# A change to a kernel

A Trainium2 kernel in raw Bass. Each change is traced through the code before it is run; then its result is given, and at the end why.

## The inputs

From the reference program:

~~~python
kernel_name = 'mk_adj_preln_d2_adj_256_10ca76'
~~~

The reference program's inputs, by name, type and shape:

~~~text
x: float32 [8, 2048, 256]
adj: int32 [2048, 2048]
L0_gnn_Wq: float32 [256, 256]
L0_gnn_bq: float32 [256]
L0_gnn_Wk: float32 [256, 256]
L0_gnn_bk: float32 [256]
L0_gnn_Wv: float32 [256, 256]
L0_gnn_bv: float32 [256]
L0_gnn_Wo: float32 [256, 256]
L0_gnn_bo: float32 [256]
L0_gnn_gamma: float32 [256]
L0_gnn_beta: float32 [256]
L1_gnn_W: float32 [4, 256, 64]
L1_gnn_a: float32 [4, 128]
~~~

## The kernel

This version passes the check below. Parts that the changes do not touch are left out, as marked.

~~~python
from contextlib import ExitStack
import concourse.bass as bass
from concourse import mybir
ALU = mybir.AluOpType
ACT = mybir.ActivationFunctionType
AX = mybir.AxisListType
F32 = mybir.dt.float32
F32R = mybir.dt.float32r
BF16 = mybir.dt.bfloat16
I32 = mybir.dt.int32
I8 = mybir.dt.int8
F8 = mybir.dt.float8e4
P = 128
F = 256
FH = F // P
N = 2048
NB = 8
H = 4
D = F // H
PAIRS = H // 2
BLK = N // P
TW = 512
T = N // TW
TB = TW // P
CHUNK = 256
KPC = CHUNK // P
CH = N // CHUNK
EPS = 1e-5
CLIP = 10.0
SCALE = D ** -0.5
CLIP_RAW = CLIP / SCALE
MAGIC = 1597463007.0
SPC = PAIRS * KPC
STEPS = CH * SPC
CPH = CH // 2
BSTEPS = T * STEPS
GPH = CPH * PAIRS
GROUPS = BSTEPS // KPC
NCONST = 10
ES = 8
SUMS = 3
NS = 13
K_AT = (1, 5, 9, 13)
GAP, GAPG = 18, 9
MASK_AT = 15
STATS_AT = (-32, -25, -18, -11)
H_AT = (-27, -20, -13, -6)
READ_AT, INV_AT, SPLIT_AT = 2, (2, 2, 3, 3), 4
PICKS = ((5, 1), (6, 0), (6, 1), (7, 1), (8, 0), (8, 1), (9, 1), (10, 1))
RES_AT, HB_AT = 1, 4
OUT_AT, STAT2_AT, AGGR2_AT, RSQRT2_AT = 11, 12, 14, (15, 15, 16, 17)
YN_AT, AFFINE_AT = (19, 21), 28
TAILG = GROUPS + AFFINE_AT + 2
XSTATS_AT, RSQRT_AT, TURN_AT = (6, 8, 22, 24), (54, 55, 56, 57), (58, 59, 60, 61)
def ln_moments(dve, link, mv, stats, eps_var, rows, n):
    for j in range(n):
        ins = dve.bn_stats(stats[:, j, :], rows(j))
    link(ins)
    dve.memset(eps_var, 0.0)
    for j in range(n):
        ins = dve.bn_aggr(mv[:, j, :], stats[:, j, :])
    link(ins)
def ln_rsqrt(dve, link, part, y, a, eps_var, mv):
    if part == 0:
        link(dve.tensor_scalar(eps_var, mv[:, :, 1], EPS, None, ALU.add))
        link(dve.tensor_scalar(y.bitcast(I32), eps_var.bitcast(I32), -0.5, MAGIC, ALU.mult, ALU.add))
    else:
        link(dve.scalar_tensor_tensor(out=a, in0=y, scalar=-0.5, in1=y, op0=ALU.mult, op1=ALU.mult))
        link(dve.tensor_tensor(a, a, eps_var, ALU.mult))
        link(dve.scalar_tensor_tensor(out=y, in0=a, scalar=1.5, in1=y, op0=ALU.add, op1=ALU.mult))
def rsqrt_steps(eng, link, part, y, a, eps_var, mv):
    if part == 0:
        link(eng.tensor_scalar(eps_var, mv[:, :, 1], EPS, None, ALU.add))
        link(eng.tensor_scalar(y.bitcast(I32), eps_var.bitcast(I32), -0.5, MAGIC, ALU.mult, ALU.add))
    else:
        link(eng.tensor_tensor(a, y, y, ALU.mult))
        link(eng.tensor_tensor(a, a, eps_var, ALU.mult))
        link(eng.tensor_scalar(a, a, -0.5, 1.5, ALU.mult, ALU.add))
        link(eng.tensor_tensor(y, y, a, ALU.mult))
def linker(dve, chain, before, part=None):
    count = [0 if part is None else 2 + (2 + 3 * (part - 1) if part else 0)]
    def link(ins):
        count[0] += 1
        ins.then_inc(chain, 1)
        dve.wait_ge(chain, before + count[0])
    return link
def layer0(nc, mask, x, adjT, wqT, wkT, wvT, woT, bq, bk, bv, bo, gamma, beta, x1, nb):
    with ExitStack() as ctx:
        def sb(name, shape, dt=F32):
            return ctx.enter_context(nc.sbuf_tensor(name, shape, dt))
        def ps(name, shape, dt=F32):
            return ctx.enter_context(nc.psum_tensor(name, shape, dt))
        def sem(name):
            return ctx.enter_context(nc.semaphore(name))
# ... lines 95 to 101 left out
        pick = sb("pick", [P, GPH, P], F32R)
# ... lines 103 to 106 left out
        v_sb = sb("v_sb", [P, BLK, F])
# ... lines 108 to 116 left out
        num = sb("num", [P, NS, TW])
        r_f = sb("r_f", [P, TW])
        r_s = sb("r_s", [P, TW], F32R)
        ctxT = sb("ctxT", [P, PAIRS, TW])
        xr = sb("xr", [P, 2, TB, F])
        hy = sb("hy", [P, 2, TB, F])
# ... lines 123 to 125 left out
        tmp2 = sb("tmp2", [P, TB])
        var2 = sb("var2", [P, TB])
        psS = ps("psS", [P, 2, 2, TW])
        psN = ps("psN", [P, PAIRS, TW])
        psD = ps("psD", [P, TW])
        psM = ps("psM", [P, TW])
        const_in = sem("const_in")
        adj_in = [sem(f"adj_in{i}") for i in range(2)]
        strip_in = [sem(f"strip_in{i}") for i in range(2)]
# ... lines 135 to 150 left out
        q_done = sem("q_done")
# ... lines 152 to 155 left out
        numcopy_done = sem("numcopy_done")
# ... lines 157 to 161 left out
        r_done = sem("r_done")
        bcast_done = sem("bcast_done")
        norm_done = sem("norm_done")
        ctx_done = sem("ctx_done")
# ... lines 166 to 169 left out
        y_done = sem("y_done")
# ... lines 171 to 178 left out
        STRIPS, LATE = BLK // 2, 10
        def strip_at(m):
            t, k = m // STRIPS + 1, m % STRIPS * 2
            return slice(k, k + 2), slice(t * TW, (t + 1) * TW)
        x_v = x.rearrange("b (t j p) f -> b t p j f", p=P, j=TB)
        x1_v = x1.rearrange("b (t j p) f -> b t p j f", p=P, j=TB)
        HALVES = 2 * T
        CTX = T * (2 * GPH - PAIRS)
        def ctx_until(g):
            i = g % (2 * GPH)
            return g // (2 * GPH) * (2 * GPH - PAIRS) + (i + 1 if i < PAIRS else i + 1 - PAIRS)
        SUMMED = GPH - PAIRS
        def sum_of(n):
            h, i = divmod(n, GPH)
            return h * SUMMED + i if i < SUMMED else None
        def place(s):
            return s % STEPS // SPC * KPC + s % KPC, s // KPC % PAIRS
        def half_at(k, off):
            h, r = divmod(k - off, GPH)
            return h - 1 if r == 0 and 1 <= h <= HALVES else None
        def tile_at(k, off):
            t, r = divmod(k - off, 2 * GPH)
            return t - 1 if r == 0 and 1 <= t <= T else None
        def picked(k, where):
            return [(half_at(k, off), i) for i, (off, at) in enumerate(PICKS)
                    if at == where and half_at(k, off) is not None]
        def alive(b, k):
            return [(b, k)] + ([(b - 1, k + GROUPS + GAPG)] if b and k + GROUPS + GAPG < TAILG else [])
        def groups_of(b):
            return range(GROUPS + GAPG if b + 1 < nb else TAILG)
        def turned(t):
            return psN if t else psS[:, 0]
        def turned_at(t):
            return K_AT[t - 1] + 1 if t else 0
        def tile_of(v, b, t):
            return v[b:b + 1, t:t + 1].rearrange("o q p j f -> (o q p) j f")
        block = ctx.enter_context(nc.Block())
        @block.sync
        def _(sp):
            def load_x(b, t):
                if b:
                    sp.wait_ge(tr_done, (b - 1) * T + t + 1)
                sp.dma_start(xin[:, t], tile_of(x_v, b, t)).then_inc(x_in[t], 16)
            def load_adjacency():
                for k in range(2):
                    sp.dma_start(stage[k], adj_v[:, 8 * k:8 * k + 8, 0:TW]).then_inc(adj_in[k], 16)
            def load_strip(m):
                if m >= 2:
                    sp.wait_ge(strip_done, m - 1)
                blocks, cols = strip_at(m)
                sp.dma_start(strip[m % 2], adj_v[:, blocks, cols]).then_inc(strip_in[m % 2], 16)
            def load_residual(b, t):
                n = b * T + t
                if n >= 2:
                    sp.wait_ge(o_done, n - 1)
                else:
                    sp.wait_ge(strip_done, (T - 1) * STRIPS)
                sp.dma_start(xr[:, n % 2], tile_of(x_v, b, t)).then_inc(xr_in[n % 2], 16)
            def store(b, t):
                n = b * T + t
                sp.wait_ge(o_done, n + 1)
                sp.dma_start(tile_of(x1_v, b, t), hy[:, n % 2]).then_inc(x1_out[n % 2], 16)
            load_x(0, 0)
            load_x(0, 1)
# ... lines 243 to 270 left out
        def _(pool):
            count = [0]
            def chain(ins):
                count[0] += 1
                ins.then_inc(pool_chain, 1)
                pool.wait_ge(pool_chain, count[0])
# ... lines 277 to 304 left out
            def convert_strip(m):
                blocks, cols = strip_at(m)
                pool.wait_ge(strip_in[m % 2], 16 * (m // 2 + 1))
                pool.tensor_scalar(mask[:, blocks, cols], strip[m % 2], 2 * CLIP_RAW, -CLIP_RAW, ALU.mult, ALU.add)\
                    .then_inc(strip_done, 1)
            def sum_blocks(b, g):
                n = b * GROUPS + g
                q = sum_of(n)
                if q is None:
                    return
                pool.wait_ge(exp_done, KPC * (n + 1))
                if q >= SUMS:
                    h, i = divmod(q - SUMS, SUMMED)
                    pool.wait_ge(sums_done, h * CPH + i // PAIRS + 1)
                pool.tensor_tensor(e_sum[:, q % SUMS], e_sb[:, KPC * n % ES], e_sb[:, (KPC * n + 1) % ES], ALU.add)\
                    .then_inc(esum_done, 1)
            def add_to_ctx(b, g):
                n, i, pair = b * GROUPS + g, g % (2 * GPH), g % PAIRS
                if i < PAIRS:
                    return
                pool.wait_ge(norm_done, n + 1)
                if i < 2 * PAIRS:
                    tile = b * T + g // (2 * GPH)
                    if tile:
                        pool.wait_ge(oproj_done, 2 * tile)
                    pool.tensor_tensor(ctxT[:, pair, :], num[:, (n - PAIRS) % NS, :], num[:, n % NS, :],
                                       ALU.add).then_inc(ctx_done, 1)
                else:
                    pool.wait_ge(ctx_done, b * CTX + ctx_until(g - PAIRS))
                    pool.tensor_tensor(ctxT[:, pair, :], ctxT[:, pair, :], num[:, n % NS, :], ALU.add)\
                        .then_inc(ctx_done, 1)
            def rsqrt_of(b, k):
                for part in range(4):
                    t = tile_at(k, RSQRT2_AT[part])
                    if t is not None:
                        if part == 0:
                            pool.wait_ge(mv2_done, b * T + t + 1)
                        rsqrt_steps(pool, chain, part, rs2[:, :], tmp2[:, :], var2[:, :], mv2)
                        if part == 3:
                            chain(pool.tensor_tensor(nmr2[:, :], mv2[:, :, 0], rs2[:, :], ALU.mult))
                            pool.tensor_scalar(nmr2[:, :], nmr2[:, :], -1.0, None, ALU.mult).then_inc(stats2_done, 1)
            def next_rsqrt(b, k):
                if k in RSQRT_AT:
                    part = RSQRT_AT.index(k)
                    if part == 0:
                        pool.wait_ge(x_mv_done, b)
                    rsqrt_steps(pool, chain, part, rs[:, b % 2, :], tmp[:, :], var[:, :], mv)
                    if part == 3:
                        chain(pool.tensor_tensor(nmr[:, b % 2, :], mv[:, :, 0], rs[:, b % 2, :], ALU.mult))
                        pool.tensor_scalar(nmr[:, b % 2, :], nmr[:, b % 2, :], -1.0, None, ALU.mult).then_inc(stats_done, 1)
            def affine(b, k):
                t = tile_at(k, HB_AT)
                if t is not None:
                    n = b * T + t
                    pool.wait_ge(hr_done, n + 1)
                    pool.tensor_tensor(hy[:, n % 2], hy[:, n % 2], b_o[:, None, :].to_broadcast([P, TB, F]),
                                       ALU.add).then_inc(hb_done, 1)
                t = tile_at(k, HB_AT + 1)
                if t is not None:
# ... lines 364 to 371 left out
                if t is not None:
                    n = b * T + t
                    pool.tensor_tensor(hy[:, n % 2], hy[:, n % 2], xr[:, n % 2], ALU.add).then_inc(o_done, 1)
            for m in range((T - 1) * STRIPS - LATE):
                convert_strip(m)
            for b in range(nb):
                for k in groups_of(b):
                    for bb, kk in alive(b, k):
                        for where in range(2):
                            for half, i in picked(kk - 1, where):
                                add_to_ctx(bb, half * GPH + i)
                    if 1 <= k <= GROUPS:
                        sum_blocks(b, k - 1)
                        if b == 0 and k <= LATE:
# ... lines 386 to 392 left out
        def _(act):
            def turn_h(b, t):
                act.wait_ge(stats_done, t + 1 if b == 0 else T + b)
                for j in range(TB):
                    n = TB * t + j
                    ins = act.activation(xin[:, t, j, :], xin[:, t, j, :], ACT.Relu,
                                         bias=nmr[:, b % 2, n:n + 1], scale=rs[:, b % 2, n:n + 1])
                ins.then_inc(h_done, 1)
            def prepare(b, v):
                for t in range(T):
                    if v == turned_at(t):
                        act.wait_ge(tr_done, b * T + t + 1)
                        act.activation(hT[:, t % 2, 0, :], turned(t)[:, 0, :], ACT.Copy).then_inc(hT_done[0], 1)
                    if v == K_AT[t] + 1:
                        for pair in range(PAIRS):
                            act.wait_ge(kproj_done, b * (T * PAIRS) + t * PAIRS + pair + 1)
                            act.activation(kT[:, pair, t * TW:(t + 1) * TW], psS[:, 1, pair, :], ACT.Identity,
                                           bias=b_k[:, pair:pair + 1]).then_inc(k_done, 1)
            def copy_numerators(b, g):
                n = b * GROUPS + g
                act.wait_ge(num_done, n + 1)
                if n >= NS:
                    o, p = divmod(n - NS, GROUPS)
                    act.wait_ge(ctx_done, o * CTX + ctx_until(p))
                act.activation(num[:, n % NS, :], psN[:, g % PAIRS, :], ACT.Copy).then_inc(numcopy_done, 1)
            def follow(b, k):
                half = half_at(k, READ_AT)
                if half is not None:
                    h = b * HALVES + half
                    act.wait_ge(sums_done, (h + 1) * CPH)
                    if h:
                        act.wait_ge(r_done, h)
                    act.activation(r_f[:, :], psD[:, :], ACT.Copy).then_inc(sums_read, 1)
                half = half_at(k, SPLIT_AT)
                if half is not None:
                    h = b * HALVES + half
                    act.wait_ge(inv_done, h + 1)
                    if h:
                        act.wait_ge(bcast_done, h * GPH)
                    act.activation(r_s[:, :], r_f[:, :], ACT.Copy).then_inc(inv_hi_done, 1)
                t = tile_at(k, RES_AT)
                if t is not None:
                    m = b * T + t
                    act.wait_ge(xr_in[m % 2], 16 * (m // 2 + 1))
                    if m >= 2:
                        act.wait_ge(x1_out[m % 2], 16 * (m // 2))
                    for j in range(TB):
                        n = TB * t + j
                        ins = act.activation(hy[:, m % 2, j, :], xr[:, m % 2, j, :], ACT.Relu,
                                             bias=nmr[:, b % 2, n:n + 1], scale=rs[:, b % 2, n:n + 1])
                    ins.then_inc(hr_done, 1)
                for i in range(2):
                    t = tile_at(k, YN_AT[i])
                    if t is not None:
                        n = b * T + t
                        act.wait_ge(stats2_done, n + 1)
                        for j in (2 * i, 2 * i + 1):
                            ins = act.activation(hy[:, n % 2, j, :], hy[:, n % 2, j, :], ACT.Identity,
                                                 bias=nmr2[:, j:j + 1], scale=rs2[:, j:j + 1])
                        if i:
                            ins.then_inc(yn_done, 1)
# ... lines 454 to 482 left out
        def _(dve):
            count, count2 = [0], [0]
            def link(ins):
                count[0] += 1
                ins.then_inc(ln_chain, 1)
                dve.wait_ge(ln_chain, count[0])
            def link2(ins):
                count2[0] += 1
                ins.then_inc(ln2_chain, 1)
                dve.wait_ge(ln2_chain, count2[0])
            def scale_means(b, blocks):
                dve.scalar_tensor_tensor(out=nmr[:, b % 2, blocks], in0=mv[:, blocks, 0], scalar=-1.0,
                                         in1=rs[:, b % 2, blocks], op0=ALU.mult, op1=ALU.mult)\
                   .then_inc(stats_done, 1)
            def first_norms(v):
                for t in range(T):
                    blocks = slice(TB * t, TB * t + TB)
                    if v == STATS_AT[t]:
                        dve.wait_ge(x_in[t], 16)
                        ln_moments(dve, link, mv[:, blocks], stats, var[:, blocks], lambda j: xin[:, t, j, :], TB)
                    part = v - STATS_AT[t] - 1
                    if 0 <= part < 4:
                        ln_rsqrt(dve, link, part, rs[:, 0, blocks], tmp[:, blocks], var[:, blocks], mv[:, blocks])
                    if part == 3:
                        scale_means(0, blocks)
# ... lines 508 to 522 left out
            def prepare(b, v):
                for t in range(T):
# ... lines 525 to 527 left out
                    if v == K_AT[t] + 2:
                        for pair in range(PAIRS):
                            dve.wait_ge(qproj_done, b * (T * PAIRS) + t * PAIRS + pair + 1)
                            dve.tensor_scalar(qT[:, pair, t * TW:(t + 1) * TW], psS[:, 0, pair, :],
                                              b_q[:, pair:pair + 1], None, ALU.add).then_inc(q_done, 1)
                    j = v - K_AT[t] - 3
                    if 0 <= j < TB // 2:
                        n = TB * t + 2 * j
                        dve.wait_ge(vproj_done, b * (BLK // 2) + n // 2 + 1)
                        dve.tensor_tensor(v_sb[:, n:n + 2, :],
                                          psS[:, 1, j, :].rearrange("p (a f) -> p a f", a=2),
                                          b_v[:, None, :].to_broadcast([P, 2, F]), ALU.add).then_inc(v_done, 1)
            def normalize(b, g):
                n = b * GROUPS + g
                dve.wait_ge(bcast_done, n + 1)
                dve.wait_ge(numcopy_done, n + 1)
                dve.tensor_tensor(num[:, n % NS, :], num[:, n % NS, :], psM[:, :], ALU.mult).then_inc(norm_done, 1)
            def take_output(b, k):
                for j in range(2):
                    t = tile_at(k, OUT_AT + 1 + j)
                    if t is not None:
                        n = b * T + t
                        dve.wait_ge(oproj_done, 2 * n + j + 1)
                        dve.wait_ge(hb_done, n + 1)
                        dve.tensor_tensor(hy[:, n % 2, 2 * j:2 * j + 2, :], psM[:, :].rearrange("p (a f) -> p a f", a=2),
                                          hy[:, n % 2, 2 * j:2 * j + 2, :], ALU.add).then_inc(y_done, 1)
            def clip(b, s):
                n, (kb, _) = b * BSTEPS + s, place(s)
                cols = slice(s // STEPS * TW, (s // STEPS + 1) * TW)
                if n >= ES:
                    dve.wait_ge(num_done, (n - ES) // KPC + 1)
                    q = sum_of((n - ES) // KPC)
                    if q is None:
                        dve.wait_ge(sums_done, (n - ES) // SPC + 1)
                    else:
                        dve.wait_ge(esum_done, q + 1)
                if b == 0 and s % STEPS == 0 and s:
                    dve.wait_ge(strip_done, s // STEPS * STRIPS)
                dve.wait_ge(scores_done, n + 1)
                dve.scalar_tensor_tensor(
                    out=e_sb[:, n % ES], in0=psS[:, s % 2], scalar=-CLIP_RAW,
                    in1=mask[:, kb, cols][:, None, :].to_broadcast([P, 2, TW]),
                    op0=ALU.max, op1=ALU.min).then_inc(clip_done, 1)
            def invert(b, k):
                for j in range(TB):
                    half = half_at(k, INV_AT[j])
                    if half is not None:
                        h = b * HALVES + half
                        cols = slice(j * P, (j + 1) * P)
                        if j == 0:
                            dve.wait_ge(sums_read, h + 1)
                        ins = dve.reciprocal(r_f[:, cols], r_f[:, cols])
                        if j == TB - 1:
                            ins.then_inc(inv_done, 1)
                half = half_at(k, SPLIT_AT)
                if half is not None:
                    h = b * HALVES + half
                    dve.wait_ge(inv_hi_done, h + 1)
                    dve.scalar_tensor_tensor(out=r_s[:, :], in0=r_s[:, :].bitcast(F32), scalar=lo_rows[:, 0:1],
                                             in1=r_f[:, :], op0=ALU.mult, op1=ALU.add).then_inc(r_done, 1)
            def norm_output(b, k):
                for i in range(2):
                    t = tile_at(k, STAT2_AT + i)
                    if t is not None:
                        n = b * T + t
                        dve.wait_ge(y_done, 2 * n + i + 1)
                        for j in (2 * i, 2 * i + 1):
                            ins = dve.bn_stats(st2[:, j, :], hy[:, n % 2, j, :])
                        link2(ins)
                t = tile_at(k, AGGR2_AT)
                if t is not None:
                    if b or t:
                        dve.wait_ge(yn_done, b * T + t)
                    for j in range(TB):
                        ins = dve.bn_aggr(mv2[:, j, :], st2[:, j, :])
                    ins.then_inc(mv2_done, 1)
            for v in range(-STEPS, GAP):
# ... lines 605 to 608 left out
                if v == MASK_AT:
                    dve.wait_ge(adj_in[0], 16)
                    dve.tensor_scalar(mask[:, 0:8, 0:TW], stage[0], 2 * CLIP_RAW, -CLIP_RAW,
                                      ALU.mult, ALU.add).then_inc(mask_done[0], 1)
            dve.wait_ge(consts_done, 1)
            dve.wait_ge(mask_done[0], 1)
            dve.wait_ge(mask_done[1], 1)
            for b in range(nb):
                for k in groups_of(b):
                    for bb, kk in alive(b, k):
                        take_output(bb, kk)
                        for half, i in picked(kk, 0):
                            normalize(bb, half * GPH + i)
                    if k < GROUPS:
                        clip(b, 2 * k)
                        clip(b, 2 * k + 1)
                    for bb, kk in alive(b, k):
                        for half, i in picked(kk, 1):
                            normalize(bb, half * GPH + i)
                        invert(bb, kk)
                        norm_output(bb, kk)
                    if b + 1 < nb:
# ... lines 631 to 634 left out
        def _(pe):
            def product(out, left, right):
                for c in range(FH):
                    ins = pe.matmul(out, left(c), right(c), start=c == 0, stop=c == FH - 1)
                return ins
            def turn(b, t, first):
                pe.wait_ge(h_done, b * T + t + 1)
                if t == 0 and not first:
                    pe.wait_ge(clip_done, b * BSTEPS - 1)
                if t == 1 and not first:
                    pe.wait_ge(numcopy_done, b * GROUPS)
                for c in range(FH):
                    for j in range(TB):
                        ins = pe.transpose(turned(t)[:, c, j * P:(j + 1) * P], xin[:, t, j, c * P:(c + 1) * P], ident[:, :])
                ins.then_inc(tr_done, 1)
            def prepare(b, v, first):
                n = b * (T * PAIRS)
                for t in range(T):
                    if v == K_AT[t]:
# ... lines 654 to 659 left out
                                pe.wait_ge(v_done, n + (t - 1) * PAIRS + pair + 1)
                            product(psS[:, 1, pair, :], lambda c: w_s[:, c, pair * P:(pair + 1) * P],
                                    lambda c: hT[:, t % 2, c, :]).then_inc(kproj_done, 1)
                        if t + 1 < T:
                            turn(b, t + 1, first)
                    if v == K_AT[t] + 1:
                        for pair in range(PAIRS):
                            if t:
                                pe.wait_ge(q_done, n + (t - 1) * PAIRS + pair + 1)
                            product(psS[:, 0, pair, :], lambda c: w_s[:, 2 * FH + c, pair * P:(pair + 1) * P],
                                    lambda c: hT[:, t % 2, c, :]).then_inc(qproj_done, 1)
                    j = v - K_AT[t] - 2
                    if 0 <= j < TB // 2:
                        pe.wait_ge(k_done, n + t * PAIRS + j + 1)
                        for a in range(2):
                            nodes = slice((2 * j + a) * P, (2 * j + a + 1) * P)
# ... lines 676 to 678 left out
            def scores(b, s):
                t, (kb, pair) = s // STEPS, place(s)
                if s >= 2:
                    pe.wait_ge(clip_done, b * BSTEPS + s - 1)
                if s == 0:
                    pe.wait_ge(k_done, (b + 1) * (T * PAIRS))
                    pe.wait_ge(q_done, (b + 1) * (T * PAIRS))
                if s == 1:
                    pe.wait_ge(v_done, (b + 1) * (BLK // 2))
                for i in range(2):
                    rows = slice(64 * i, 64 * i + 64)
                    ins = pe.matmul(psS[:, s % 2, i, :], kT[rows, pair, kb * P:(kb + 1) * P],
                                    qT[rows, pair, t * TW:(t + 1) * TW], start=True, stop=True)
                ins.then_inc(scores_done, 1)
            def numerators(b, g):
                for u in (2 * g, 2 * g + 1):
                    (kb, pair), n = place(u), b * BSTEPS + u
                    pe.wait_ge(exp_done, n + 1)
                    if u % KPC == 0 and g >= PAIRS:
                        pe.wait_ge(numcopy_done, b * GROUPS + g - 1)
                    for part in range(4):
                        i, col = part // 2, (2 * pair) * D + 32 * part
                        ins = pe.matmul(psN[32 * part:32 * part + 32, pair, :], v_sb[:, kb, col:col + 32],
                                        e_sb[:, n % ES, i, :], start=u % KPC == 0, stop=u % KPC == KPC - 1,
                                        skip_group_check=True)
                ins.then_inc(num_done, 1)
            def denominators(b, ch):
                c, n = ch % CPH, b * (GROUPS // PAIRS) + ch
                if c == 0 and n >= CPH:
                    pe.wait_ge(sums_read, n // CPH)
                q = sum_of(PAIRS * n)
                if q is None:
# ... lines 711 to 718 left out
                        ins = pe.matmul(psD[32 * hd:32 * hd + 32, :], hot[:, c, :], e_sum[:, (q + hd // 2) % SUMS, hd % 2, :],
                                        start=c == 0, stop=False, skip_group_check=True)
                ins.then_inc(sums_done, 1)
            def broadcast(b, half, i):
                h = b * HALVES + half
                if i == 0:
                    pe.wait_ge(r_done, h + 1)
                if i == 0 and h >= 2 and h % 2 == 0:
                    pe.wait_ge(y_done, h)
                elif h or i:
                    pe.wait_ge(norm_done, h * GPH + i)
                rows = slice(64 * (i % PAIRS), 64 * (i % PAIRS) + 64)
                pe.matmul(psM[:, :], pick[rows, i, :], r_s[rows, :], start=True, stop=True).then_inc(bcast_done, 1)
            def project(b, k):
                for j in range(2):
                    t = tile_at(k, OUT_AT + j)
                    if t is not None:
                        n = b * T + t
                        if j == 0:
                            pe.wait_ge(ctx_done, b * CTX + ctx_until(2 * GPH * (t + 1) - 1))
                        else:
                            pe.wait_ge(y_done, 2 * n + 1)
                        for a in range(2):
                            col = (2 * j + a) * P
                            for pair in range(PAIRS):
                                ins = pe.matmul(psM[:, a * F:(a + 1) * F], ctxT[:, pair, col:col + P],
                                                w_o[:, pair, :], start=pair == 0, stop=pair == PAIRS - 1)
                        ins.then_inc(oproj_done, 1)
            pe.wait_ge(ident_done, 1)
# ... lines 748 to 752 left out
            for b in range(nb):
                for k in groups_of(b):
                    if k == GROUPS and b + 1 < nb:
                        turn(b + 1, 0, False)
                    for bb, kk in alive(b, k):
                        for half, i in picked(kk, 0):
                            broadcast(bb, half, i)
                    if k < GROUPS:
                        scores(b, 2 * k)
                        scores(b, 2 * k + 1)
                    for bb, kk in alive(b, k):
                        for half, i in picked(kk, 1):
                            broadcast(bb, half, i)
                    if 1 <= k <= GROUPS:
                        numerators(b, k - 1)
                    if k % 2 and 3 <= k < GROUPS + 2 and sum_of(k - 3) is not None:
# ... lines 769 to 777 left out
XW = D + 1
PARTS = 3
KC = 4
KCH = BLK // KC
TT = 2
TH = T // TT
SW = TT * TW
SU = H * TH
U = SU * TT
SLOTS = U * KCH
RING = 2 * KCH
BANKS = 6
ALPHA = 0.2
SHIFT = 60.0
EDGE = 0x40
SIGN_LEAD = 10
MASK_LEAD = 8
LN0, LN_STEP = -8, 12
H_AT1, TR_AT1, HT_AT1, WH_AT1, COPY_AT1 = 1, 3, 5, (7, 11), (9, 13)
RS_W = 41
EJ_W = 42
EIT_W, EIC_W = 43, 44
CEN_W, EXP_W, XQV_W = 46, 47, 48
MULT_W = (48, 1, 14, 30)
HI_W = (51, 3, 18, 34)
REST_W = (52, 4, 19, 35)
MID_W = (54, 6, 21, 37)
LO_W = (55, 7, 22, 38)
ELU_W = tuple(SLOTS - 6 + KCH * t for t in range(T))
PREP_FROM = -20
def layer1(nc, mask, x1, w, a1, a2, out, nb):
    with ExitStack() as ctx:
        def sb(name, shape, dt=F32):
            return ctx.enter_context(nc.sbuf_tensor(name, shape, dt))
        def ps(name, shape, dt=F32):
            return ctx.enter_context(nc.psum_tensor(name, shape, dt))
        def sem(name):
            return ctx.enter_context(nc.semaphore(name))
        ei_d = nc.dram_tensor("ei_between", [nb, H, N], F32).ap()
        mx_d = nc.dram_tensor("max_between", [nb, P * H], F32).ap()
# ... lines 818 to 877 left out
        q_done = sem("q_done")
# ... lines 879 to 902 left out
        def tile_of(v, b, t):
            return v[b:b + 1, t:t + 1].rearrange("o q p j f -> (o q p) j f")
        FIRST, LAST = PREP_FROM - SLOTS, nb * SLOTS + 24
        def preparing(g):
            return [(b, g - SLOTS * (b - 1)) for b in range(nb) if PREP_FROM <= g - SLOTS * (b - 1) < SLOTS]
        def own(g):
            return [(b, g - SLOTS * b) for b in range(nb) if 0 <= g - SLOTS * b < SLOTS + 24]
        def weighed(g, at):
            found = [(b, 0, s - at[0]) for b, s in preparing(g)]
            found += [(b, hd, s - at[hd]) for b, s in own(g) for hd in range(1, H)]
            return [(b, hd, br) for b, hd, br in found if br in (0, 1)]
        def tile_at(g, at):
            return [(b, (s - LN0 - at) // LN_STEP) for b, s in preparing(g)
                    if 0 <= s - LN0 - at < T * LN_STEP and (s - LN0 - at) % LN_STEP == 0]
        block = ctx.enter_context(nc.Block())
        @block.sync
        def _(sp):
            def load_x(b, t):
                n = b * T + t
                if n >= 2:
                    sp.wait_ge(tr_done, n - 1)
                sp.dma_start(xin[:, t % 2], tile_of(x_v, b, t)).then_inc(x_in[t % 2], 16)
            def exchange_max(b):
                sp.wait_ge(mxp_done, b + 1)
                sp.dma_start(mx_d[b].rearrange("(p h) -> p h", h=H), mx_p[:, :]).then_inc(mx_out, 16)
                sp.wait_ge(mx_out, 16 * (b + 1))
                if b >= 1:
                    sp.wait_ge(d_done, b)
                sp.dma_start(mxB[:, :], mx_d[b].partition_broadcast(P)).then_inc(mx_in, 16)
            def store_ei(b):
                sp.wait_ge(eis_done, b + 1)
                for kb in range(BLK):
                    sp.dma_start(ei_d[b, :, kb * P:(kb + 1) * P], eiT[kb * H:(kb + 1) * H, :]).then_inc(ei_out, 16)
            def spread_ei(V):
                b, v = divmod(V, SU)
                sp.wait_ge(ei_out, 16 * BLK * (b + 1))
                if V >= 2:
                    sp.wait_ge(sign_done, KCH * (V - 1))
                sp.dma_start(eiB[:, V % 2, :], ei_d[b, v // TH, v % TH * SW:(v % TH + 1) * SW].partition_broadcast(P))\
                  .then_inc(ei_in[V % 2], 16)
            def load_xo(b, t):
                if b or t:
                    sp.wait_ge(fin_done, b * T + t)
                sp.dma_start(xo[:, :, :], tile_of(x_v, b, t)).then_inc(xo_in, 16)
            def store(b, t):
                sp.wait_ge(fin_done, b * T + t + 1)
                sp.dma_start(tile_of(out_v, b, t), o_sb[:, TB * t:TB * t + TB, :]).then_inc(out_done[t], 16)
# ... lines 950 to 972 left out
        def _(pool):
            def mix(UN):
                b, u = divmod(UN, U)
                hd, t = divmod(u, T)
                r, blocks = red[:, UN % 2], slice(TB * t, TB * t + TB)
                pool.wait_ge(red_done, UN * TB + TB)
                pool.wait_ge(q_done, b + 1)
                for br in range(2):
                    ins = pool.tensor_tensor(r[:, :, br, :], r[:, :, br, :],
                                             cq[:, b % 2, br, blocks, hd][:, :, None].to_broadcast([P, TB, XW]), ALU.mult)
                ins.then_inc(mix_chain, 1)
                pool.wait_ge(mix_chain, UN + 1)
                pool.tensor_tensor(r[:, :, 0, :], r[:, :, 0, :], r[:, :, 1, :], ALU.add).then_inc(mix_done, 1)
            def divide(UN):
                b, u = divmod(UN, U)
                hd, t = divmod(u, T)
                r, blocks = red[:, UN % 2], slice(TB * t, TB * t + TB)
                pool.wait_ge(rden_done, UN + 1)
                if hd == 0 and b:
                    pool.wait_ge(out_done[t], b * 16)
                pool.tensor_tensor(o_sb[:, blocks, hd * D:(hd + 1) * D], r[:, :, 0, 0:D],
                                   rden[:, UN % 2, :][:, :, None].to_broadcast([P, TB, D]), ALU.mult).then_inc(o_done, 1)
            def finish(b, t):
                rows = slice(TB * t, TB * t + TB)
                pool.wait_ge(elu_done, b * T + t + 1)
                pool.wait_ge(xo_in, 16 * (b * T + t + 1))
                pool.tensor_tensor(o_sb[:, rows, :], em[:, t % 2], xo[:, :, :], ALU.add).then_inc(fin_done, 1)
# ... lines 1000 to 1042 left out
            def elu(b, t):
                act.wait_ge(o_done, b * U + (H - 1) * T + t + 1)
                if b or t >= 2:
                    act.wait_ge(fin_done, b * T + t - 1)
                act.activation(em[:, t % 2], o_sb[:, TB * t:TB * t + TB, :], ACT.Relu, scale=-1.0).then_inc(minus_done, 1)
                act.wait_ge(minus_done, b * T + t + 1)
                act.activation(em[:, t % 2], em[:, t % 2], ACT.Exp, scale=-1.0).then_inc(en_done, 1)
# ... lines 1050 to 1092 left out
            def chain(ins):
                count[0] += 1
                ins.then_inc(ln_chain, 1)
                dve.wait_ge(ln_chain, count[0])
            def piece(n):
                V, c = divmod(n, KCH)
                words, th = SW // 4, V % TH
                edges = adj_w[:, KC * c:KC * c + KC, th * words:(th + 1) * words]
                r = n % RING
                dve.wait_ge(sign_done, n + 1)
                dve.tensor_tensor(neg_w[:, r], neg_w[:, r], edges, ALU.bitwise_and).then_inc(neg_done, 1)
                dve.wait_ge(neg_done, n + 1)
                dve.tensor_tensor(pos_w[:, r], edges, neg_w[:, r], ALU.bitwise_xor).then_inc(pos_done, 1)
            def reduce(UN):
                if UN >= 2:
                    dve.wait_ge(o_done, UN - 1)
                for j in range(TB):
                    i = UN * TB + j
                    dve.wait_ge(acc_done, i + 1)
                    dve.tensor_reduce(red[:, UN % 2, j], psA[:, i % BANKS, 0:2 * PARTS * XW].rearrange(
                        "p (r c e) -> p r e c", r=2, c=PARTS), AX.X, ALU.add).then_inc(red_done, 1)
            def invert(UN):
                dve.wait_ge(mix_done, UN + 1)
                dve.reciprocal(rden[:, UN % 2, :], red[:, UN % 2, :, 0, D]).then_inc(rden_done, 1)
            def norm(b, t):
                dve.wait_ge(x_in[t % 2], 16 * (b * 2 + t // 2 + 1))
                ln_moments(dve, chain, mv[:, TB * t:TB * t + TB], stats, tmp[:, 0:TB], lambda j: xin[:, t % 2, j, :], TB)
                for j in range(TB):
                    ins = dve.tensor_scalar(xin[:, t % 2, j, :], xin[:, t % 2, j, :], mv[:, TB * t + j, 0:1], 0.0,
                                            ALU.subtract, ALU.max)
                ins.then_inc(h_done, 1)
            def low(b, hd, br):
                dve.wait_ge(mid_done, b * (2 * H) + 2 * hd + br + 1)
                mid, lo = (xy[:, hd % 2, br, :, i, :] for i in (1, 2))
                dve.tensor_tensor(lo, xf[:, br], mid, ALU.subtract).then_inc(xy_done, 1)
            def edge_terms(b):
                for i in range(2):
                    dve.wait_ge(wh_done[i], 2 * T * (b + 1))
                if b >= 2:
                    dve.wait_ge(sign_done, SU * KCH * (b - 1))
                rows = rs[:, :, None].to_broadcast([P, BLK, H])
                dve.tensor_tensor(eis[:, :, :], wh[:, b % 2, :, :, D], rows, ALU.mult).then_inc(ei_done, 1)
                chain(dve.tensor_tensor(ejb[:, b % 2], wh[:, b % 2, :, :, D + 1], rows, ALU.mult))
                dve.wait_ge(ei_done, b + 1)
                dve.tensor_reduce(mx_p[:, :], ejb[:, b % 2].rearrange("p k h -> p h k"), AX.X, ALU.max).then_inc(mxp_done, 1)
# ... lines 1138 to 1266 left out
def build(nc, x, adjT, wqT, wkT, wvT, woT, bq, bk, bv, bo, gamma, beta, w, a1, a2, out):
    x1 = nc.dram_tensor("x_between", [NB, N, F], F32).ap()
    with nc.sbuf_tensor("mask", [P, BLK, N], I8) as mask:
        layer0(nc, mask, x, adjT, wqT, wkT, wvT, woT, bq, bk, bv, bo, gamma, beta, x1, NB)
        layer1(nc, mask, x1, w, a1, a2, out, NB)
def kernel(**inputs):
# ... lines 1273 to 1287 left out
    for name, v in laid_out.items():
        arrays[name] = np.ascontiguousarray(v)
        args.append(nc.dram_tensor(name, v.shape, mybir.dt.from_np(v.dtype), kind="ExternalInput").ap())
    args.append(nc.dram_tensor("out", (NB, N, F), F32, kind="ExternalOutput").ap())
# ... lines 1292 to 1295 left out
~~~

## The check

Each version is built for the chip and then run in the instruction-level simulator with its race detector on. The run must end, and the outputs must be finite and agree with the reference within bounds. A version can fail by a data race, a semaphore race, a deadlock, NaN or inf, wrong values, a read of memory that it has not written, or a refusal by the build. The simulator fills memory that was never written with NaN and refuses most reads of bytes that still belong to an earlier tile.

## Change 1, to the kernel above

~~~diff
--- before.py
+++ after.py
@@ -39,14 +39,14 @@
 NCONST = 10
 ES = 8
 SUMS = 3
-NS = 13
+NS = 14
 K_AT = (1, 5, 9, 13)
 GAP, GAPG = 18, 9
 MASK_AT = 15
 STATS_AT = (-32, -25, -18, -11)
 H_AT = (-27, -20, -13, -6)
 READ_AT, INV_AT, SPLIT_AT = 2, (2, 2, 3, 3), 4
-PICKS = ((5, 1), (6, 0), (6, 1), (7, 1), (8, 0), (8, 1), (9, 1), (10, 1))
+PICK_AT = (5, 6, 7, 8)
 RES_AT, HB_AT = 1, 4
 OUT_AT, STAT2_AT, AGGR2_AT, RSQRT2_AT = 11, 12, 14, (15, 15, 16, 17)
 YN_AT, AFFINE_AT = (19, 21), 28
@@ -126,9 +126,9 @@
         tmp2 = sb("tmp2", [P, TB])
         var2 = sb("var2", [P, TB])
         psS = ps("psS", [P, 2, 2, TW])
-        psN = ps("psN", [P, PAIRS, TW])
+        psN = ps("psN", [P, TW])
         psD = ps("psD", [P, TW])
-        psM = ps("psM", [P, TW])
+        psM = ps("psM", [P, PAIRS, TW])
         const_in = sem("const_in")
         adj_in = [sem(f"adj_in{i}") for i in range(2)]
         strip_in = [sem(f"strip_in{i}") for i in range(2)]
@@ -183,10 +183,10 @@
         x_v = x.rearrange("b (t j p) f -> b t p j f", p=P, j=TB)
         x1_v = x1.rearrange("b (t j p) f -> b t p j f", p=P, j=TB)
         HALVES = 2 * T
-        CTX = T * (2 * GPH - PAIRS)
+        CTX = T * (CH - 1)
         def ctx_until(g):
-            i = g % (2 * GPH)
-            return g // (2 * GPH) * (2 * GPH - PAIRS) + (i + 1 if i < PAIRS else i + 1 - PAIRS)
+            chunk = g // PAIRS
+            return chunk // CH * (CH - 1) + max(chunk % CH, 1)
         SUMMED = GPH - PAIRS
         def sum_of(n):
             h, i = divmod(n, GPH)
@@ -199,17 +199,19 @@
         def tile_at(k, off):
             t, r = divmod(k - off, 2 * GPH)
             return t - 1 if r == 0 and 1 <= t <= T else None
-        def picked(k, where):
-            return [(half_at(k, off), i) for i, (off, at) in enumerate(PICKS)
-                    if at == where and half_at(k, off) is not None]
+        def picked(k):
+            return [(half_at(k, off), c) for c, off in enumerate(PICK_AT) if half_at(k, off) is not None]
+        def slots(n):
+            first = n // PAIRS * PAIRS % NS
+            return num[:, first:first + PAIRS, :]
         def alive(b, k):
             return [(b, k)] + ([(b - 1, k + GROUPS + GAPG)] if b and k + GROUPS + GAPG < TAILG else [])
         def groups_of(b):
             return range(GROUPS + GAPG if b + 1 < nb else TAILG)
         def turned(t):
-            return psN if t else psS[:, 0]
+            return psS[:, 0]
         def turned_at(t):
-            return K_AT[t - 1] + 1 if t else 0
+            return K_AT[t - 1] + 3 if t else 0
         def tile_of(v, b, t):
             return v[b:b + 1, t:t + 1].rearrange("o q p j f -> (o q p) j f")
         block = ctx.enter_context(nc.Block())
@@ -318,21 +320,20 @@
                     pool.wait_ge(sums_done, h * CPH + i // PAIRS + 1)
                 pool.tensor_tensor(e_sum[:, q % SUMS], e_sb[:, KPC * n % ES], e_sb[:, (KPC * n + 1) % ES], ALU.add)\
                     .then_inc(esum_done, 1)
-            def add_to_ctx(b, g):
-                n, i, pair = b * GROUPS + g, g % (2 * GPH), g % PAIRS
-                if i < PAIRS:
+            def add_to_ctx(b, half, c):
+                chunk = half % 2 * CPH + c
+                if chunk == 0:
                     return
-                pool.wait_ge(norm_done, n + 1)
-                if i < 2 * PAIRS:
-                    tile = b * T + g // (2 * GPH)
+                n = b * GROUPS + half * GPH + c * PAIRS
+                pool.wait_ge(norm_done, (b * HALVES + half) * CPH + c + 1)
+                if chunk == 1:
+                    tile = b * T + half // 2
                     if tile:
                         pool.wait_ge(oproj_done, 2 * tile)
-                    pool.tensor_tensor(ctxT[:, pair, :], num[:, (n - PAIRS) % NS, :], num[:, n % NS, :],
-                                       ALU.add).then_inc(ctx_done, 1)
+                    pool.tensor_tensor(ctxT[:, :, :], slots(n - PAIRS), slots(n), ALU.add).then_inc(ctx_done, 1)
                 else:
-                    pool.wait_ge(ctx_done, b * CTX + ctx_until(g - PAIRS))
-                    pool.tensor_tensor(ctxT[:, pair, :], ctxT[:, pair, :], num[:, n % NS, :], ALU.add)\
-                        .then_inc(ctx_done, 1)
+                    pool.wait_ge(ctx_done, b * CTX + ctx_until(half * GPH + c * PAIRS - PAIRS))
+                    pool.tensor_tensor(ctxT[:, :, :], ctxT[:, :, :], slots(n), ALU.add).then_inc(ctx_done, 1)
             def rsqrt_of(b, k):
                 for part in range(4):
                     t = tile_at(k, RSQRT2_AT[part])
@@ -377,9 +378,8 @@
             for b in range(nb):
                 for k in groups_of(b):
                     for bb, kk in alive(b, k):
-                        for where in range(2):
-                            for half, i in picked(kk - 1, where):
-                                add_to_ctx(bb, half * GPH + i)
+                        for half, c in picked(kk - 1):
+                            add_to_ctx(bb, half, c)
                     if 1 <= k <= GROUPS:
                         sum_blocks(b, k - 1)
                         if b == 0 and k <= LATE:
@@ -414,7 +414,7 @@
                 if n >= NS:
                     o, p = divmod(n - NS, GROUPS)
                     act.wait_ge(ctx_done, o * CTX + ctx_until(p))
-                act.activation(num[:, n % NS, :], psN[:, g % PAIRS, :], ACT.Copy).then_inc(numcopy_done, 1)
+                act.activation(num[:, n % NS, :], psN[:, :], ACT.Copy).then_inc(numcopy_done, 1)
             def follow(b, k):
                 half = half_at(k, READ_AT)
                 if half is not None:
@@ -428,7 +428,7 @@
                     h = b * HALVES + half
                     act.wait_ge(inv_done, h + 1)
                     if h:
-                        act.wait_ge(bcast_done, h * GPH)
+                        act.wait_ge(bcast_done, h * CPH)
                     act.activation(r_s[:, :], r_f[:, :], ACT.Copy).then_inc(inv_hi_done, 1)
                 t = tile_at(k, RES_AT)
                 if t is not None:
@@ -537,11 +537,11 @@
                         dve.tensor_tensor(v_sb[:, n:n + 2, :],
                                           psS[:, 1, j, :].rearrange("p (a f) -> p a f", a=2),
                                           b_v[:, None, :].to_broadcast([P, 2, F]), ALU.add).then_inc(v_done, 1)
-            def normalize(b, g):
-                n = b * GROUPS + g
-                dve.wait_ge(bcast_done, n + 1)
-                dve.wait_ge(numcopy_done, n + 1)
-                dve.tensor_tensor(num[:, n % NS, :], num[:, n % NS, :], psM[:, :], ALU.mult).then_inc(norm_done, 1)
+            def normalize(b, half, c):
+                n, h = b * GROUPS + half * GPH + c * PAIRS, b * HALVES + half
+                dve.wait_ge(bcast_done, h * CPH + c + 1)
+                dve.wait_ge(numcopy_done, n + PAIRS)
+                dve.tensor_tensor(slots(n), slots(n), psM[:, :, :], ALU.mult).then_inc(norm_done, 1)
             def take_output(b, k):
                 for j in range(2):
                     t = tile_at(k, OUT_AT + 1 + j)
@@ -549,7 +549,7 @@
                         n = b * T + t
                         dve.wait_ge(oproj_done, 2 * n + j + 1)
                         dve.wait_ge(hb_done, n + 1)
-                        dve.tensor_tensor(hy[:, n % 2, 2 * j:2 * j + 2, :], psM[:, :].rearrange("p (a f) -> p a f", a=2),
+                        dve.tensor_tensor(hy[:, n % 2, 2 * j:2 * j + 2, :], psM[:, j, :].rearrange("p (a f) -> p a f", a=2),
                                           hy[:, n % 2, 2 * j:2 * j + 2, :], ALU.add).then_inc(y_done, 1)
             def clip(b, s):
                 n, (kb, _) = b * BSTEPS + s, place(s)
@@ -617,14 +617,12 @@
                 for k in groups_of(b):
                     for bb, kk in alive(b, k):
                         take_output(bb, kk)
-                        for half, i in picked(kk, 0):
-                            normalize(bb, half * GPH + i)
                     if k < GROUPS:
                         clip(b, 2 * k)
                         clip(b, 2 * k + 1)
                     for bb, kk in alive(b, k):
-                        for half, i in picked(kk, 1):
-                            normalize(bb, half * GPH + i)
+                        for half, c in picked(kk):
+                            normalize(bb, half, c)
                         invert(bb, kk)
                         norm_output(bb, kk)
                     if b + 1 < nb:
@@ -641,8 +639,8 @@
                 pe.wait_ge(h_done, b * T + t + 1)
                 if t == 0 and not first:
                     pe.wait_ge(clip_done, b * BSTEPS - 1)
-                if t == 1 and not first:
-                    pe.wait_ge(numcopy_done, b * GROUPS)
+                if t:
+                    pe.wait_ge(q_done, (b * T + t) * PAIRS)
                 for c in range(FH):
                     for j in range(TB):
                         ins = pe.transpose(turned(t)[:, c, j * P:(j + 1) * P], xin[:, t, j, c * P:(c + 1) * P], ident[:, :])
@@ -660,8 +658,6 @@
                                 pe.wait_ge(v_done, n + (t - 1) * PAIRS + pair + 1)
                             product(psS[:, 1, pair, :], lambda c: w_s[:, c, pair * P:(pair + 1) * P],
                                     lambda c: hT[:, t % 2, c, :]).then_inc(kproj_done, 1)
-                        if t + 1 < T:
-                            turn(b, t + 1, first)
                     if v == K_AT[t] + 1:
                         for pair in range(PAIRS):
                             if t:
@@ -669,6 +665,8 @@
                             product(psS[:, 0, pair, :], lambda c: w_s[:, 2 * FH + c, pair * P:(pair + 1) * P],
                                     lambda c: hT[:, t % 2, c, :]).then_inc(qproj_done, 1)
                     j = v - K_AT[t] - 2
+                    if j == 1 and t + 1 < T:
+                        turn(b, t + 1, first)
                     if 0 <= j < TB // 2:
                         pe.wait_ge(k_done, n + t * PAIRS + j + 1)
                         for a in range(2):
@@ -694,11 +692,11 @@
                 for u in (2 * g, 2 * g + 1):
                     (kb, pair), n = place(u), b * BSTEPS + u
                     pe.wait_ge(exp_done, n + 1)
-                    if u % KPC == 0 and g >= PAIRS:
-                        pe.wait_ge(numcopy_done, b * GROUPS + g - 1)
+                    if u % KPC == 0 and n:
+                        pe.wait_ge(numcopy_done, b * GROUPS + g)
                     for part in range(4):
                         i, col = part // 2, (2 * pair) * D + 32 * part
-                        ins = pe.matmul(psN[32 * part:32 * part + 32, pair, :], v_sb[:, kb, col:col + 32],
+                        ins = pe.matmul(psN[32 * part:32 * part + 32, :], v_sb[:, kb, col:col + 32],
                                         e_sb[:, n % ES, i, :], start=u % KPC == 0, stop=u % KPC == KPC - 1,
                                         skip_group_check=True)
                 ins.then_inc(num_done, 1)
@@ -719,16 +717,18 @@
                         ins = pe.matmul(psD[32 * hd:32 * hd + 32, :], hot[:, c, :], e_sum[:, (q + hd // 2) % SUMS, hd % 2, :],
                                         start=c == 0, stop=False, skip_group_check=True)
                 ins.then_inc(sums_done, 1)
-            def broadcast(b, half, i):
+            def broadcast(b, half, c):
                 h = b * HALVES + half
-                if i == 0:
+                if c == 0:
                     pe.wait_ge(r_done, h + 1)
-                if i == 0 and h >= 2 and h % 2 == 0:
+                if c == 0 and h >= 2 and h % 2 == 0:
                     pe.wait_ge(y_done, h)
-                elif h or i:
-                    pe.wait_ge(norm_done, h * GPH + i)
-                rows = slice(64 * (i % PAIRS), 64 * (i % PAIRS) + 64)
-                pe.matmul(psM[:, :], pick[rows, i, :], r_s[rows, :], start=True, stop=True).then_inc(bcast_done, 1)
+                elif h or c:
+                    pe.wait_ge(norm_done, h * CPH + c)
+                for pair in range(PAIRS):
+                    rows = slice(64 * pair, 64 * pair + 64)
+                    ins = pe.matmul(psM[:, pair, :], pick[rows, c * PAIRS + pair, :], r_s[rows, :], start=True, stop=True)
+                ins.then_inc(bcast_done, 1)
             def project(b, k):
                 for j in range(2):
                     t = tile_at(k, OUT_AT + j)
@@ -736,12 +736,10 @@
                         n = b * T + t
                         if j == 0:
                             pe.wait_ge(ctx_done, b * CTX + ctx_until(2 * GPH * (t + 1) - 1))
-                        else:
-                            pe.wait_ge(y_done, 2 * n + 1)
                         for a in range(2):
                             col = (2 * j + a) * P
                             for pair in range(PAIRS):
-                                ins = pe.matmul(psM[:, a * F:(a + 1) * F], ctxT[:, pair, col:col + P],
+                                ins = pe.matmul(psM[:, j, a * F:(a + 1) * F], ctxT[:, pair, col:col + P],
                                                 w_o[:, pair, :], start=pair == 0, stop=pair == PAIRS - 1)
                         ins.then_inc(oproj_done, 1)
             pe.wait_ge(ident_done, 1)
@@ -754,15 +752,12 @@
                 for k in groups_of(b):
                     if k == GROUPS and b + 1 < nb:
                         turn(b + 1, 0, False)
-                    for bb, kk in alive(b, k):
-                        for half, i in picked(kk, 0):
-                            broadcast(bb, half, i)
                     if k < GROUPS:
                         scores(b, 2 * k)
                         scores(b, 2 * k + 1)
                     for bb, kk in alive(b, k):
-                        for half, i in picked(kk, 1):
-                            broadcast(bb, half, i)
+                        for half, c in picked(kk):
+                            broadcast(bb, half, c)
                     if 1 <= k <= GROUPS:
                         numerators(b, k - 1)
                     if k % 2 and 3 <= k < GROUPS + 2 and sum_of(k - 3) is not None:
~~~

### Trace

1. Hunks in order.
- Constants: NS 13→14; PICKS (eight group entries) becomes PICK_AT=(5,6,7,8), one entry per chunk.
- PSUM: psN goes from two banks to one; psM goes from one to [P,2,512], two banks.
- Index helpers: CTX, ctx_until, picked and the new `slots`; turned is always psS[:,0]; turned_at is K_AT[t-1]+3.
- Pool: add_to_ctx works per chunk over ctxT[:, :, :]; its loop calls picked(kk-1).
- ACT: copy_numerators reads psN[:, :]; r_s split waits bcast_done h*CPH.
- DVE: normalize works per chunk; take_output reads psM[:, j, :]; loop loses the early pick position.
- PE: turn waits q_done instead of numcopy_done; turn(b,t+1) moves to j==1; numerators wait for one more copy; broadcast issues two matmuls; project writes psM[:, j] and loses its y_done wait; loop loses the early pick position.

2. Sizes. FH=2, PAIRS=2, T=4, TB=4, CH=8, CPH=4, GPH=8, GROUPS=64, HALVES=8. PSUM: psS 4 banks, psN 1, psD 1, psM 2, total 8 of 8. It fits, and each [512] fp32 slice is exactly one bank. SBUF grows by one num slot, 2 KiB per partition. Several buffers (e_sb, e_sum, xin) are declared in omitted lines, so the total cannot be formed; it stays a residual risk.

3. slots(n). n=0 gives slots 0,1; n=12 gives 12,13; n=14 wraps to 0,1; n=64 gives 64%14=8, slots 8,9. NS is even, so a pair never straddles. ACT writes group n into n%14: group 64 into 8, group 65 into 9. These agree. Even groups have pair 0, matching ctxT[:,0] and psM[:,0].

4. ctx_until. Groups 0..3 give 1; groups 4,5 give 2; groups 14,15 give 7; groups 16..19 give 7+1=8; group 63 gives 28. CTX=4*7=28. The adder skips chunk 0 and increments once for chunks 1..7, so the counts match. Chunk 0's slots are read by chunk 1's add, and value 1 is that add, so ACT's reuse wait covers it.

5. norm_done. One increment per chunk. Pool waits (b*8+half)*4+c+1: half 0, c=1 waits 2; half 1, c=0 waits 5; b=1 half 0 c=1 waits 34. Normalisations are issued in that order. For chunk≥2 the ctx wait is the preceding chunk: chunk 2 asks ctx_until(2)=1, chunk 4 asks ctx_until(6)=3. For chunk 1, oproj_done 2*tile shows the previous tile's projection has read ctxT, and that projection waited for its adds. WAR and WAW are both closed.

6. Broadcast and psM. Half h chunk c is at k=8*half+13+c. c=0 of an even h≥2 waits y_done≥h: for b=0, half 2, y_done 2 means both outputs of tile 0 are read. For b=1 half 0, h=8 and y_done 8 is tile 3. Other cases wait norm_done h*4+c, which is every earlier normalisation. h=0,c=0 touches fresh banks. Could the two matmuls, on row tiles 0 and 64, collide in one bank? They write psM[:,0] and psM[:,1], separate banks, so the row-tile hazard described on the Trainium skill's "PSUM — Partial Sum Buffer" page does not arise. Only the second increments bcast_done; the TensorE page states matmuls complete in program order, so that increment covers both.

7. pick index c*PAIRS+pair runs 0..7, rows 64*pair; the same (row, index) pairs as before. DVE reads psM over two banks with one SBUF input and one PSUM input: a single PSUM tensor input, legal. Numerator copies: numcopy_done≥n+2 covers both slots.

8. r_s. ACT split for half h is at 8*half+12, waiting bcast_done h*4. Previous half's last broadcast is at 8*half+8. All four have been counted; values fit.

9. Project without y_done. j=0 (k=16t+27) waits all seven ctx adds, hence every normalisation that read either bank. j=1 writes psM[:,1] while DVE may read psM[:,0]: different banks. DVE waits oproj 2n+j+1. The next broadcast (k=16t+29) waits both y. The removed wait is therefore no longer needed.

10. psN. numerators(g) waits numcopy_done≥64b+g when n is nonzero: all earlier groups have been copied, including across batches (b=1,g=0 waits 64). The bank is free. Each group is two accumulating matmuls per quadrant, start on the first. No two groups are open together.

11. Deadlock over slots. Group 14 reuses slot 0 and waits ctx_done≥1, chunk 1's add at pool k=15, needing DVE and PE at k=14. PE at k=16 numerators(15) waits copy(14). Every dependence points to an earlier iteration or to an earlier step of the same one. Chunk 3 frees at k=17 and is reused by group 20. Project of tile t finishes at k=16t+28, before pool needs it at 16t+31. Batch edge: half 7 picks are at 69..72, pool adds its last at kk=73, which is new k=0 through alive. The range is covered.

12. Tighter copy wait. numerators(k-1) now needs copy(k-2), earlier copy(k-3). If ACT's loop copies group k-2 in iteration k, after exps whose scores PE issued earlier in its own iteration k, it proceeds; a lag of k-1 also proceeds. A lag of three would hang if the copy comes after that iteration's exps, but ACT's loop is omitted and cannot be decided here.

13. Preparation. turn(b,1) comes at v=4 (K_AT[0]+3), before V's j=1. It writes psS[:,0], last read by DVE's Q at v=3; the wait q_done≥(4b+1)*2 covers both pairs of tile 0. For t=3: v=12, q_done≥(4b+3)*2. ACT copies at turned_at=4, matching. Q of tile 1 at v=6 rewrites psS[:,0] after K at v=5; the hT wait lies in the omitted part of prepare. hT[:, (t+1)%2] was last read by tile t-1's V, issued earlier on PE; tr_done covers it. V writes psS[:,1], other banks.

14. Cycle there? DVE at v=4 takes V j=0 (PE v=3) and probably its half of the turned tile (PE v=4); the turn at PE v=4 waits only q_done from DVE v=3 and h_done. V j=1 waits k_done from ACT v=2. K at v=5 waits V from DVE v=5, which needs PE v=4. No loop. scores(b,0) waits all k_done and q_done; last Q is at 15 and last V at 17, inside GAP=18.

15. turn(b+1,0) keeps clip_done 128(b+1)-1, so s=126 in psS[:,0] has been read. The removed numcopy wait guarded psN, which turn no longer writes.

16. Weighing. No fault was found. The riskiest access is the transposes in psS[:,0] between Q projections, closed by `pe.wait_ge(q_done, (b * T + t) * PAIRS)`. Next is psM sharing, closed by y_done and norm_done. What remains uncertain is SBUF space for 2 KiB more and ACT's omitted loop lag. The forecast is a pass.

Verdict before the run: it passes the check (chance of passing: 80 in 100).

### Result

The version passed the check. It also gave the right result on a Trainium2 chip.

## Why change 1 passed

A near version failed with a data race:

~~~text
PsumBankConflict: PSUM bank conflict (core 0): PE WRITE(psM) and the earlier PE WRITE(psM) both use PSUM bank 7, partitions 0-31, and nothing orders them: the earlier instruction is PE instruction #273 and engine PE is only synchronized with PE instructions through #260. PSUM collision: two Tensor Engine matmuls from different row tiles (stationary operands at SBUF partitions 0 and 64, tiling mode 64x128) write the same PSUM bank quadrant (partitions 0-127 and 0-127) without ordering. The PE array runs different row tiles of one tiling mode concurrently; on trn2 this is NRT error 1004 (PSUM_COLLISION) at 4 or more fp32 columns per matmul and silently wrong sums at 1-2 columns.
[cut]
~~~

From that version to this one (the hunks that bear on the fault; 17 others are left out):

~~~diff
--- before.py
+++ after.py
@@ -127,7 +127,7 @@
         var2 = sb("var2", [P, TB])
         psS = ps("psS", [P, 2, 2, TW])
-        psN = ps("psN", [P, PAIRS, TW])
+        psN = ps("psN", [P, TW])
         psD = ps("psD", [P, TW])
-        psM = ps("psM", [P, TW])
+        psM = ps("psM", [P, PAIRS, TW])
         const_in = sem("const_in")
         adj_in = [sem(f"adj_in{i}") for i in range(2)]
@@ -185,5 +185,4 @@
         HALVES = 2 * T
         CTX = T * (CH - 1)
-        HW = TW // 2
         def ctx_until(g):
             chunk = g // PAIRS
@@ -725,17 +718,15 @@
                                         start=c == 0, stop=False, skip_group_check=True)
                 ins.then_inc(sums_done, 1)
-            def broadcast(b, half, i):
+            def broadcast(b, half, c):
                 h = b * HALVES + half
-                if i == 0:
+                if c == 0:
                     pe.wait_ge(r_done, h + 1)
-                if i == 0 and h >= 2 and h % 2 == 0:
+                if c == 0 and h >= 2 and h % 2 == 0:
                     pe.wait_ge(y_done, h)
-                elif h or i:
-                    pe.wait_ge(norm_done, h * GPH + i)
+                elif h or c:
+                    pe.wait_ge(norm_done, h * CPH + c)
                 for pair in range(PAIRS):
                     rows = slice(64 * pair, 64 * pair + 64)
-                    ins = pe.matmul(psM[:, pair * HW:(pair + 1) * HW], pick[rows, i // PAIRS * PAIRS + pair, :],
-                                    r_s[rows, i % PAIRS * HW:(i % PAIRS + 1) * HW], start=True, stop=True,
-                                    skip_group_check=True)
+                    ins = pe.matmul(psM[:, pair, :], pick[rows, c * PAIRS + pair, :], r_s[rows, :], start=True, stop=True)
                 ins.then_inc(bcast_done, 1)
             def project(b, k):
~~~

The place most easily broken is the pair of matmuls in one `broadcast` call. They take `r_s[rows, :]` from partitions 0 and 64, so they are two row tiles, and no wait stands between them. The rule is in the message and on the Trainium skill's PSUM page: matmuls from different row tiles of one tiling mode may not write one bank quadrant unordered.

`pe.matmul(psM[:, pair, :], ...)`, with psM shaped `[P, PAIRS, TW]`, keeps it right. Each pair's 512 fp32 columns fill one 2 KiB bank, so the two writes never share one. The second bank comes from psN shrinking to `[P, TW]`: 4+1+1+2 = 8.

The near version kept psM at `[P, TW]`, one bank, and wrote its halves as `psM[:, pair * HW:(pair + 1) * HW]`. Disjoint columns do not help. Its message names PE writes to psM in bank 7, operands at partitions 0 and 64, mode 64x128. The message numbers only the earlier write, #273. The pair is likely the two matmuls of one call, because `norm_done` or `y_done` orders successive calls.

The original kernel also had one psM bank and alternated rows 0 and 64, but issued one matmul per call. From the second call on, `pe.wait_ge(norm_done, h * GPH + i)` or the `y_done` wait came first.

The trace in hindsight. The forecast was right. Step 6 decided it: it asked whether row tiles 0 and 64 could collide and closed that with `psM[:,0] and psM[:,1], separate banks`, which is the near version's fault. Step 16 ranks the transposes in psS[:,0] as riskiest and psM sharing next, while the near run points at psM. The pass settles for this version the SBUF doubt of step 2 and the copy lag of step 12, both resting on left-out lines. The trace's "A lag of three would hang" is not run. Step 13 left an hT wait, and step 14 said "probably" of a DVE read, both in the partly omitted prepare; the pass reports no fault there.

To carry over. When a change issues two matmuls of one tiling mode back to back whose operands start at different row tiles, check that their outputs lie in different PSUM banks or quadrants, or that a wait or an explicit drain stands between them; disjoint columns of one bank quadrant are not enough.
